# A change to a kernel

A Trainium2 kernel in raw Bass. Each change is traced through the code before it is run; then its result is given, and at the end why.

## The inputs

From the reference program:

~~~python
kernel_name = 'mk_sandwich_d1_jaxref_r8_bac0d4'
_drawn_inputs = setup_inputs
def setup_inputs(seed: int=0):
    np.random.seed(seed)
    _w = jnp.asarray
    def _L0_attn_setup():
        import jax, jax.numpy as jnp
        import numpy as np
        import math
        B, L, D, H = (2, 256, 128, 16)
        def _log_sparse_mask(L):
            m = np.zeros((L, L), dtype=bool)
            for i in range(L):
                for k in range(int(math.log2(i + 1)) + 1):
                    j = i - 2 ** k
                    if j >= 0:
                        m[i, j] = True
                m[i, i] = True
            return m
        key = jax.random.key(seed)
        ks = jax.random.split(key, 9)
        s = 0.02
        return {'x': jax.random.normal(ks[0], (B, L, D), dtype=jnp.float32), 'Wq': jax.random.normal(ks[1], (D, D), dtype=jnp.float32) * s, 'bq': jnp.zeros((D,), dtype=jnp.float32), 'Wk': jax.random.normal(ks[2], (D, D), dtype=jnp.float32) * s, 'bk': jnp.zeros((D,), dtype=jnp.float32), 'Wv': jax.random.normal(ks[3], (D, D), dtype=jnp.float32) * s, 'bv': jnp.zeros((D,), dtype=jnp.float32), 'Wo': jax.random.normal(ks[4], (D, D), dtype=jnp.float32) * s, 'bo': jnp.zeros((D,), dtype=jnp.float32)}
    _L0_attn_in = _L0_attn_setup()
    def _L0_ffn_setup():
        import jax, jax.numpy as jnp
        import numpy as np
        import math
        BETA = 0.9
        THRESHOLD = 1.0
        NUM_STEPS = 5
        ALPHA = 2.0
        @jax.custom_vjp
        def spike_fn(u):
            return (u > 0).astype(u.dtype)
        def _spike_fwd(u):
            return (spike_fn(u), u)
        def _spike_bwd(u, g):
            s = jnp.pi / 2.0 * ALPHA * u
            return (g * (ALPHA / 2.0) / (1.0 + s * s),)
        spike_fn.defvjp(_spike_fwd, _spike_bwd)
        key = jax.random.key(seed)
        k1, k2, k3 = jax.random.split(key, 3)
        n_embd = 128
        x = jax.random.normal(k1, (4, 256, n_embd), dtype=jnp.float32)
        W_fc = jax.random.normal(k2, (4 * n_embd, n_embd), dtype=jnp.float32) / math.sqrt(n_embd)
        W_proj = jax.random.normal(k3, (n_embd, 4 * n_embd), dtype=jnp.float32) / math.sqrt(4 * n_embd)
        return {'x': x, 'W_fc': W_fc, 'W_proj': W_proj}
    _L0_ffn_in = _L0_ffn_setup()
    _d = {'L0_attn_x': _L0_attn_in['x'], 'L0_attn_Wq': _L0_attn_in['Wq'], 'L0_attn_bq': _L0_attn_in['bq'], 'L0_attn_Wk': _L0_attn_in['Wk'], 'L0_attn_bk': _L0_attn_in['bk'], 'L0_attn_Wv': _L0_attn_in['Wv'], 'L0_attn_bv': _L0_attn_in['bv'], 'L0_attn_Wo': _L0_attn_in['Wo'], 'L0_attn_bo': _L0_attn_in['bo'], 'L0_ffn_W_fc': _L0_ffn_in['W_fc'], 'L0_ffn_W_proj': _L0_ffn_in['W_proj']}
    _x0 = _d['L0_attn_x']
    _d['L0_attn_x'] = jax.random.normal(jax.random.fold_in(jax.random.key(seed), 1), (4, 1024, 128), dtype=_x0.dtype)
    del _x0
    return _d
def setup_inputs(seed=0):
    import zlib
    import numpy as np
    out = dict(_drawn_inputs(seed))
    spreads = {'L0_attn_bq': (0.0, 0.8),
     'L0_attn_bk': (0.0, 0.8),
     'L0_attn_bv': (0.0, 0.1),
     'L0_attn_bo': (0.0, 0.1)}
    factors = {'L0_attn_Wq': 8.0, 'L0_attn_Wk': 8.0}
    for name, (base, spread) in spreads.items():
        noise = np.random.default_rng([zlib.crc32(name.encode()), seed]).standard_normal(out[name].shape)
        drawn = base * np.exp(spread * noise) if base else spread * noise
        out[name] = jnp.asarray(drawn.astype(out[name].dtype))
    for name, factor in factors.items():
        out[name] = (out[name] * factor).astype(out[name].dtype)
    return out
~~~

## The kernel

This version passes the check below.

~~~python
from contextlib import ExitStack
import numpy as np
import concourse.bass as bass
from concourse import mybir
F32 = mybir.dt.float32
F32R = mybir.dt.float32r
ALU = mybir.AluOpType
ACT = mybir.ActivationFunctionType
AX = mybir.AxisListType
BETA, THRESHOLD, STEPS = 0.9, 1.0, 5
EPS = 1e-5
P = 128
PE_ORDER = [
    ("values", 0, 0), ("attention", -1, 1), ("scores", 0, 0), ("scores", 0, 1), ("scores", 0, 2),
    ("turn ff", -1, 0), ("up", -1, 0), ("down", -1, 0), ("turn in", 1, 0), ("turn in", 1, 1),
    ("queries", 1, 0), ("keys", 1, 0), ("turn ff", -1, 1), ("up", -1, 1), ("down", -1, 1),
    ("spread", 0, 0), ("spread", 0, 1), ("attention", 0, 0)]
ACT_ORDER = [
    ("values", 0, 0), ("attention", -1, 1), ("norm mid", -1, 0), ("norm ff", -1, 0),
    ("norm mid", -1, 1), ("turned ff", -1, 0), ("hidden", -1, 0), ("exp", 0, 0),
    ("outputs", -1, 0), ("norm in", 1, 0), ("norm in", 1, 1), ("turned in", 1, 0),
    ("turned in", 1, 1), ("norm ff", -1, 1), ("queries, keys", 1, 0), ("turned ff", -1, 1),
    ("high parts", 0, 0), ("hidden", -1, 1), ("outputs", -1, 1), ("norm out", -1, 0),
    ("norm out", -1, 1), ("attention", 0, 0)]
DVE_ORDER = [
    ("products", 0, 0), ("moments mid", -1, 0), ("products", 0, 1), ("moments ff", -1, 0),
    ("products", 0, 2), ("moments mid", -1, 1), ("moments in", 1, 0), ("moments in", 1, 1),
    ("max and shift", 0, 0), ("moments ff", -1, 1), ("sum of v", 0, 0), ("inverse", 0, 0),
    ("spikes", -1, 0), ("moments out", -1, 0), ("weights * v", 0, 0), ("spikes", -1, 1),
    ("moments out", -1, 1), ("weights * v", 0, 1)]
POOL_ORDER = [
    ("rsqrt mid", -1, 0), ("residual", -1, 0), ("rsqrt ff", -1, 0), ("rsqrt mid", -1, 1),
    ("residual", -1, 1), ("rsqrt in", 1, 0), ("rsqrt in", 1, 1), ("differences", 0, 0),
    ("rsqrt ff", -1, 1), ("normalise", 0, 0), ("low parts", 0, 0), ("rsqrt out", -1, 0),
    ("final", -1, 0), ("merge", 0, 0), ("rsqrt out", -1, 1), ("final", -1, 1), ("merge", 0, 1)]
BANKS = {"values": 2, "queries": 2, "keys": 2, "turn in": 1, "turn ff": 1, "attention": 1,
         "up": 4, "down": 1}
X_ORDER = [(stage, lag, part, BANKS[stage]) for stage, lag, part in PE_ORDER if stage in BANKS]
def spikes_of(y):
    y = np.float32(y)
    mem, spikes = np.float32(0), 0
    for _ in range(STEPS):
        reset = np.float32(mem - np.float32(THRESHOLD) > 0)
        mem = np.float32(np.float32(np.float32(BETA) * mem) + y) - reset * np.float32(THRESHOLD)
        spikes += int(mem - np.float32(THRESHOLD) > 0)
    return spikes
def spike_thresholds():
    found = []
    for n in range(STEPS):
        low, high = np.float32(0), np.float32(2 * THRESHOLD)
        while np.nextafter(low, high) < high:
            middle = np.float32((low + high) / 2)
            if middle in (low, high):
                middle = np.nextafter(low, high)
            low, high = (middle, high) if spikes_of(middle) <= n else (low, middle)
        found.append(float(low))
    return found
def log_sparse_block(nc, x, wq_t, bq, wk_t, bk, wv_t, bv, wo_t, bo, wfc_t, wproj_t, out):
    B, L, D = x.shape
    H = 16
    HD = D // H
    FF = wfc_t.shape[1]
    FB = FF // P
    TB = L // P
    HALF = L // 2
    OFFSETS = [0] + [1 << k for k in range(L.bit_length() - 1)]
    NK = len(OFFSETS)
    SLOTS = NK + 1
    BASE = NK
    PAD = OFFSETS[-1]
    SCALE = 1.0 / float(np.sqrt(HD))
    GROUPS = [range(g, min(g + 4, NK)) for g in range(0, NK, 4)]
    PAIRS = [(k, k + 1) for k in range(0, NK - 1, 2)]
    THRESHOLDS = spike_thresholds()
    SPREADS = []
    for h in range(2):
        t0, t1 = h * TB // 2, (h + 1) * TB // 2
        SPREADS.append([(pair, t, 2) for pair in PAIRS for t in range(t0, t1, 2)]
                       + [((NK - 1,), t, 2) for t in range(t0, t1, 2) if t * P >= PAD]
                       + [((BASE,), t0, TB // 2)])
    NW = 3
    NX = 2
    S0, NS = len(SPREADS[0]), len(SPREADS[0]) + len(SPREADS[1])
    assert D == P and L == 1024 and NS % NW == 0 and SLOTS * P == 3 * 512
    x_rows = x.rearrange("b (i p) d -> b p i d", p=P)
    out_rows = out.rearrange("b (i p) d -> b p i d", p=P)
    ctx = ExitStack()
    with ctx:
        def sb(name, shape, dt=F32):
            return ctx.enter_context(nc.sbuf_tensor(name, shape, dt))
        def pb(name, shape, dt=F32):
            return ctx.enter_context(nc.psum_tensor(name, shape, dt))
        def sem(name):
            return ctx.enter_context(nc.semaphore(name))
        wq_sb, wk_sb, wv_sb, wo_sb = (sb(n, [P, D]) for n in ("wq_sb", "wk_sb", "wv_sb", "wo_sb"))
        wfc_sb = sb("wfc_sb", [P, FF])
        wproj_sb = sb("wproj_sb", [P, FB, D])
        bias_cols = sb("bias_cols", [P, 3])
        bo_row = sb("bo_row", [P, D])
        bo_hi, bo_lo = sb("bo_hi", [P, D], F32R), sb("bo_lo", [P, D], F32R)
        first_row = sb("first_row", [P, P])
        first_row_r = sb("first_row_r", [P, P], F32R)
        ident = sb("ident", [P, P])
        head_sum = sb("head_sum", [P, 2, 32])
        spread = sb("spread", [P, TB, P])
        spread_r = sb("spread_r", [P, TB, P], F32R)
        neg_half = sb("neg_half", [P, TB])
        x_all = sb("x_all", [P, B, TB, D])
        xn_in, xn_ff = sb("xn_in", [P, TB, D]), sb("xn_ff", [P, TB, D])
        xnT_in, xnT_ff = sb("xnT_in", [P, L]), sb("xnT_ff", [P, L])
        qT, kT = sb("qT", [P, L]), sb("kT", [P, L])
        vT = sb("vT", [P, PAD + L])
        v_parts = sb("v_parts", [P, 2])
        v_total = sb("v_total", [P, 1])
        qk = sb("qk", [P, NK, L])
        wv = sb("wv", [P, NK, L])
        s_max, s_sum, z_inv = sb("s_max", [P, P]), sb("s_sum", [P, P]), sb("z_inv", [P, P])
        es = sb("es", [P, SLOTS, P])
        wt = sb("wt", [P, SLOTS, P])
        wt_hi, wt_lo = sb("wt_hi", [P, SLOTS, P], F32R), sb("wt_lo", [P, SLOTS, P], F32R)
        attn = sb("attn", [P, TB, D])
        hid = sb("hid", [P, FB, L])
        y_sb = sb("y_sb", [P, TB, D])
        spikes = sb("spikes", [P, TB, D])
        LN = ("in", "mid", "ff", "out")
        sums = {n: sb(f"sums_{n}", [P, TB, 6]) for n in LN}
        mom = {n: sb(f"mom_{n}", [P, TB, 2]) for n in LN}
        neg_mean = {n: sb(f"neg_mean_{n}", [P, TB]) for n in LN}
        var_eps = {n: sb(f"var_eps_{n}", [P, TB]) for n in LN}
        rstd = {n: sb(f"rstd_{n}", [P, TB]) for n in LN}
        shift = {n: sb(f"shift_{n}", [P, TB]) for n in LN}
        scores = pb("scores", [P, SLOTS, P])
        wbank = [pb(f"wbank{i}", [P, 512]) for i in range(NW)]
        xbank = [pb(f"xbank{i}", [P, 512]) for i in range(NX)]
        NG = len(GROUPS)
        MERGES = [(0, 2, 2), (4, 6, 4), (0, 4, 4), (0, 8, 5)]
        NM = len(MERGES)
        NLOADS = 9
        def first(b):
            return isinstance(b, int) and b == 0
        def fill(stage, b, h=0):
            at = [(name, half) for name, _, half, _ in X_ORDER].index((stage, h))
            step = b - X_ORDER[at][1]
            def banks(it, upto):
                return sum(n for _, lag, _, n in X_ORDER[:upto] if 0 <= it + lag < B)
            if isinstance(step, int):
                return sum(banks(it, len(X_ORDER)) for it in range(-1, step)) + banks(step, at)
            whole = banks(1, len(X_ORDER))
            return (step - 1) * whole + sum(banks(it, len(X_ORDER)) for it in (-1, 0)) + banks(1, at)
        def fill_bank(stage, b, h=0):
            lag = next(lag for name, lag, half, _ in X_ORDER if (name, half) == (stage, h))
            return fill(stage, b if isinstance(b, int) else 1 + lag, h) % NX
        def run(engine, order, stages):
            for it in range(-1, B + 1):
                for stage, lag, part in order:
                    if 0 <= it + lag < B:
                        stages[stage](it + lag, part)
        def per_slot(row):
            return row.unsqueeze(1).to_broadcast([P, NK, P])
        def rows_of(bank):
            return xbank[bank][:, :].rearrange("p (i d) -> p i d", d=D)
        def half_rows(h):
            return slice(4 * h, 4 * h + 4)
        def two_offsets(tokens, step):
            partitions, run = tokens.ap
            return bass.AP(tensor=tokens.tensor, offset=tokens.offset,
                           ap=[list(partitions), [step, 2], list(run)])
        weights_in, bo_in, x_in, stored = sem("weights_in"), sem("bo_in"), sem("x_in"), sem("stored")
        pool_set, dve_set = sem("pool_set"), sem("dve_set")
        ln_sums = {n: sem(f"ln_sums_{n}") for n in LN}
        ln_mom = {n: sem(f"ln_mom_{n}") for n in LN}
        ln_var = {n: sem(f"ln_var_{n}") for n in LN}
        ln_rstd = {n: sem(f"ln_rstd_{n}") for n in LN}
        ln_shift = {n: sem(f"ln_shift_{n}") for n in LN}
        ln_done = {n: sem(f"ln_done_{n}") for n in LN}
        x_filled, x_emptied = sem("x_filled"), sem("x_emptied")
        hid_ready = sem("hid_ready")
        v_summed = sem("v_summed")
        qk_ready = sem("qk_ready")
        scores_ready = sem("scores_ready")
        max_ready, shifted, exp_ready = sem("max_ready"), sem("shifted"), sem("exp_ready")
        sum_ready, z_ready, inv_ready = sem("sum_ready"), sem("z_ready"), sem("inv_ready")
        diff_ready, wt_ready = sem("diff_ready"), sem("wt_ready")
        hi_ready, lo_ready = sem("hi_ready"), sem("lo_ready")
        spread_ready = sem("spread_ready")
        wv_ready = sem("wv_ready")
        merged = sem("merged")
        x1_ready, out_ready = sem("x1_ready"), sem("out_ready")
        spike_step = sem("spike_step")
        block = ctx.enter_context(nc.Block())
        @block.sync
        def _(sp):
            def load_x(b):
                sp.dma_start(x_all[:, b, :, :], x_rows[b, :, :, :]).then_inc(x_in, 16)
            load_x(0)
            loads = [(wq_sb[:, :], wq_t), (wk_sb[:, :], wk_t), (bias_cols[:, 0:1], bq),
                     (bias_cols[:, 1:2], bk), (bias_cols[:, 2:3], bv), (wv_sb[:, :], wv_t),
                     (wo_sb[:, :], wo_t), (wfc_sb[:, :], wfc_t),
                     (wproj_sb[:, :, :], wproj_t.rearrange("(f p) d -> p f d", p=P))]
            assert len(loads) == NLOADS
            for dst, src in loads:
                sp.dma_start(dst, src).then_inc(weights_in, 16)
            sp.wait_ge(pool_set, 1)
            sp.dma_start(bo_row[0:1, :], bo).then_inc(bo_in, 16)
            for b in range(1, B):
                sp.wait_ge(x_in, 16 * b)
                load_x(b)
            for b in range(B):
                for h in range(2):
                    sp.wait_ge(out_ready, 2 * b + h + 1)
                    sp.dma_start(out_rows[b, :, half_rows(h), :], x_all[:, b, half_rows(h), :])\
                        .then_inc(stored, 16)
            sp.wait_ge(stored, 16 * 2 * B)
        @block.gpsimd
        def _(pool):
            g = nc.gpsimd
            g.memset(bo_row[:, :], 0.0).then_inc(pool_set, 1)
            g.memset(ident[:, :], 0.0)
            g.memset(first_row[:, :], 0.0)
            g.memset(head_sum[:, :, :], 1.0)
            g.memset(spread[:, :, :], 0.0)
            g.memset(neg_half[:, :], -0.5).then_inc(pool_set, 1)
            pool.wait_ge(pool_set, 2)
            g.affine_select(out=ident[:, :], in_=ident[:, :], compare_op=ALU.not_equal, fill=1.0,
                            base=0, pattern=[[-1, P]], channel_multiplier=1)
            g.affine_select(out=first_row[:, :], in_=first_row[:, :], compare_op=ALU.not_equal,
                            fill=1.0, base=0, pattern=[[0, P]], channel_multiplier=1)
            g.affine_select(out=head_sum[:, :, :], in_=head_sum[:, :, :], compare_op=ALU.is_ge,
                            fill=0.0, base=0, pattern=[[HD * H, 2], [-HD, 2 * H]],
                            channel_multiplier=1).then_inc(pool_set, 1)
            pool.wait_ge(pool_set, 3)
            g.affine_select(out=head_sum[:, :, :], in_=head_sum[:, :, :], compare_op=ALU.is_ge,
                            fill=0.0, base=HD - 1, pattern=[[-HD * H, 2], [HD, 2 * H]],
                            channel_multiplier=-1)
            for t in range(TB):
                part = spread[:, t, :].rearrange("p (h d) -> p h d", d=HD)
                last = g.affine_select(out=part, in_=part, compare_op=ALU.not_equal, fill=1.0,
                                       base=-H * t, pattern=[[-1, H], [0, HD]], channel_multiplier=1)
            last.then_inc(pool_set, 1)
            def rsqrt(n, b, h):
                pool.wait_ge(ln_var[n], 2 * b + h + 1)
                if not first(b):
                    pool.wait_ge(ln_done[n], 2 * b + h - 1)
                r = half_rows(h)
                g.tensor_tensor(out=rstd[n][:, r], in0=var_eps[n][:, r], in1=neg_half[:, r],
                                op=ALU.pow).then_inc(ln_rstd[n], 1)
                pool.wait_ge(ln_rstd[n], 2 * b + h + 1)
                g.tensor_tensor(out=shift[n][:, r], in0=neg_mean[n][:, r], in1=rstd[n][:, r],
                                op=ALU.mult).then_inc(ln_shift[n], 1)
            def differences(b, h):
                pool.wait_ge(exp_ready, b + 1)
                if not first(b):
                    pool.wait_ge(lo_ready, b)
                g.tensor_tensor(out=wt[:, 0:NK, :], in0=es[:, 0:NK, :], in1=per_slot(es[:, BASE, :]),
                                op=ALU.subtract).then_inc(diff_ready, 1)
            def normalise(b, h):
                pool.wait_ge(inv_ready, b + 1)
                pool.wait_ge(diff_ready, b + 1)
                g.tensor_tensor(out=wt[:, BASE, :], in0=es[:, BASE, :], in1=z_inv[:, :], op=ALU.mult)
                g.tensor_tensor(out=wt[:, 0:NK, :], in0=wt[:, 0:NK, :], in1=per_slot(z_inv[:, :]),
                                op=ALU.mult).then_inc(wt_ready, 1)
            def low_parts(b, h):
                pool.wait_ge(hi_ready, b + 1)
                if not first(b):
                    pool.wait_ge(spread_ready, NS * b)
                g.tensor_tensor(out=wt_lo[:, :, :], in0=wt[:, :, :], in1=wt_hi[:, :, :].bitcast(F32),
                                op=ALU.subtract).then_inc(lo_ready, 1)
            def merge(b, h):
                tok = slice(h * HALF, (h + 1) * HALF)
                for n, (into, other, pairs) in enumerate(MERGES):
                    pool.wait_ge(wv_ready, NS * b + S0 * h + 2 * pairs)
                    if n >= 2:
                        pool.wait_ge(merged, NM * (2 * b + h) + n)
                    g.tensor_tensor(out=wv[:, into:into + 2, tok], in0=wv[:, into:into + 2, tok],
                                    in1=wv[:, other:other + 2, tok], op=ALU.add).then_inc(merged, 1)
            def residual(b, h):
                pool.wait_ge(ln_done["mid"], 2 * b + h + 1)
                r = half_rows(h)
                g.tensor_tensor(out=x_all[:, b, r, :], in0=x_all[:, b, r, :], in1=attn[:, r, :],
                                op=ALU.add).then_inc(x1_ready, 1)
            def final(b, h):
                pool.wait_ge(ln_done["out"], 2 * b + h + 1)
                r = half_rows(h)
                g.tensor_tensor(out=x_all[:, b, r, :], in0=x_all[:, b, r, :], in1=spikes[:, r, :],
                                op=ALU.add).then_inc(out_ready, 1)
            run(pool, POOL_ORDER, {
                "differences": differences, "normalise": normalise, "low parts": low_parts,
                "merge": merge, "residual": residual, "final": final,
                "rsqrt in": lambda b, h: rsqrt("in", b, h), "rsqrt mid": lambda b, h: rsqrt("mid", b, h),
                "rsqrt ff": lambda b, h: rsqrt("ff", b, h), "rsqrt out": lambda b, h: rsqrt("out", b, h)})
        @block.scalar
        def _(act):
            s = nc.scalar
            def empty(stage, b, h, n, dst, func=ACT.Identity, **more):
                act.wait_ge(x_filled, fill(stage, b, h) + n + 1)
                bank = (fill_bank(stage, b, h) + n) % NX
                src = rows_of(bank) if len(dst.shape) == 3 else xbank[bank][:, :]
                s.activation(dst, src, func, **more).then_inc(x_emptied, 1)
            def norm(n, b, h, src, dst):
                act.wait_ge(ln_shift[n], 2 * b + h + 1)
                for i in range(4 * h, 4 * h + 4):
                    row = s.activation(dst[:, i, :], src[:, i, :], ACT.Identity,
                                       bias=shift[n][:, i:i + 1], scale=rstd[n][:, i:i + 1])
                row.then_inc(ln_done[n], 1)
            def norm_in(b, h):
                if not first(b):
                    act.wait_ge(x_filled, fill("turn in", b - 1, h) + 1)
                norm("in", b, h, x_all[:, b, :, :], xn_in)
            def norm_ff(b, h):
                if not first(b):
                    act.wait_ge(x_filled, fill("turn ff", b - 1, h) + 1)
                norm("ff", b, h, x_all[:, b, :, :], xn_ff)
            def turned_in(b, h):
                if not first(b):
                    act.wait_ge(x_filled, fill("values", b - 1) + 2)
                empty("turn in", b, h, 0, xnT_in[:, h * HALF:(h + 1) * HALF])
            def turned_ff(b, h):
                if not first(b):
                    act.wait_ge(x_filled, fill("up", b - 1, h) + FB)
                empty("turn ff", b, h, 0, xnT_ff[:, h * HALF:(h + 1) * HALF])
            def queries_keys(b, h):
                if not first(b):
                    act.wait_ge(qk_ready, NG * b)
                for c, (stage, dst) in enumerate((("queries", qT), ("keys", kT))):
                    for n in range(2):
                        empty(stage, b, 0, n, dst[:, n * HALF:(n + 1) * HALF],
                              bias=bias_cols[:, c:c + 1])
            def values(b, h):
                if not first(b):
                    act.wait_ge(wv_ready, NS * b)
                for n in range(2):
                    empty("values", b, 0, n, vT[:, PAD + n * HALF:PAD + (n + 1) * HALF],
                          bias=bias_cols[:, 2:3], accum_out=v_parts[:, n:n + 1])
            def exponent(b, h):
                act.wait_ge(shifted, b + 1)
                s.activation(es[:, :, :], es[:, :, :], ACT.Exp, scale=SCALE).then_inc(exp_ready, 1)
            def high_parts(b, h):
                act.wait_ge(wt_ready, b + 1)
                if not first(b):
                    act.wait_ge(spread_ready, NS * b)
                s.activation(wt_hi[:, :, :], wt[:, :, :], ACT.Identity).then_inc(hi_ready, 1)
            def attention_rows(b, h):
                if not first(b):
                    act.wait_ge(x1_ready, 2 * b + h - 1)
                empty("attention", b, h, 0, attn[:, half_rows(h), :])
            def hidden(b, h):
                if not first(b):
                    act.wait_ge(x_filled, fill("down", b - 1, h) + 1)
                part = [hid[:, f, h * HALF:(h + 1) * HALF] for f in range(FB)]
                for f in range(FB + 1):
                    if f < FB:
                        empty("up", b, h, f, part[f], ACT.Relu)
                    if f >= 1:
                        act.wait_ge(x_emptied, fill("up", b, h) + f)
                        s.activation(part[f - 1], part[f - 1], ACT.Square).then_inc(hid_ready, 1)
            def outputs(b, h):
                if not first(b):
                    act.wait_ge(spike_step, STEPS * (2 * b + h - 1))
                empty("down", b, h, 0, y_sb[:, half_rows(h), :])
            act.wait_ge(weights_in, 16 * NLOADS)
            run(act, ACT_ORDER, {
                "values": values, "queries, keys": queries_keys, "turned in": turned_in,
                "turned ff": turned_ff, "norm in": norm_in, "norm ff": norm_ff,
                "norm mid": lambda b, h: norm("mid", b, h, attn, attn),
                "norm out": lambda b, h: norm("out", b, h, spikes, spikes),
                "exp": exponent, "high parts": high_parts, "attention": attention_rows,
                "hidden": hidden, "outputs": outputs})
        @block.vector
        def _(dve):
            v = nc.vector
            def moments(n, b, h, src, eps):
                at, r = 2 * b + h + 1, half_rows(h)
                if not first(b):
                    dve.wait_ge(ln_mom[n], at - 2)
                for i in range(4 * h, 4 * h + 4):
                    last = v.bn_stats(sums[n][:, i, :], src[:, i, :])
                last.then_inc(ln_sums[n], 1)
                dve.wait_ge(ln_sums[n], at)
                if not first(b):
                    dve.wait_ge(ln_var[n], at - 2)
                for i in range(4 * h, 4 * h + 4):
                    last = v.bn_aggr(mom[n][:, i, :], sums[n][:, i, :])
                last.then_inc(ln_mom[n], 1)
                dve.wait_ge(ln_mom[n], at)
                if not first(b):
                    dve.wait_ge(ln_shift[n], at - 2)
                v.tensor_scalar(neg_mean[n][:, r], mom[n][:, r, 0], -1.0, None, ALU.mult)
                v.tensor_scalar(var_eps[n][:, r], mom[n][:, r, 1], eps, None, ALU.add)\
                    .then_inc(ln_var[n], 1)
            def products(b, g):
                if g == 0:
                    dve.wait_ge(x_emptied, fill("keys", b) + 2)
                if not first(b):
                    dve.wait_ge(scores_ready, NG * (b - 1) + g + 1)
                for k in GROUPS[g]:
                    o = OFFSETS[k]
                    last = v.tensor_tensor(out=qk[:, k, o:L], in0=qT[:, o:L], in1=kT[:, 0:L - o],
                                           op=ALU.mult)
                last.then_inc(qk_ready, 1)
            def shift_scores(b, h):
                dve.wait_ge(scores_ready, NG * b + NG)
                v.tensor_reduce(s_max[:, :], scores[:, :, :].rearrange("p k t -> p t k"), AX.X,
                                ALU.max).then_inc(max_ready, 1)
                dve.wait_ge(max_ready, b + 1)
                if not first(b):
                    dve.wait_ge(wt_ready, b)
                v.tensor_tensor(out=es[:, :, :], in0=scores[:, :, :],
                                in1=s_max[:, :].unsqueeze(1).to_broadcast([P, SLOTS, P]),
                                op=ALU.subtract).then_inc(shifted, 1)
            def inverse(b, h):
                dve.wait_ge(exp_ready, b + 1)
                v.tensor_reduce(s_sum[:, :], es[:, 0:NK, :].rearrange("p k t -> p t k"), AX.X,
                                ALU.add).then_inc(sum_ready, 1)
                dve.wait_ge(sum_ready, b + 1)
                v.scalar_tensor_tensor(out=s_sum[:, :], in0=es[:, BASE, :], scalar=float(L - NK),
                                       in1=s_sum[:, :], op0=ALU.mult, op1=ALU.add).then_inc(z_ready, 1)
                dve.wait_ge(z_ready, b + 1)
                if not first(b):
                    dve.wait_ge(wt_ready, b)
                v.reciprocal(z_inv[:, :], s_sum[:, :]).then_inc(inv_ready, 1)
            def value_total(b, h):
                dve.wait_ge(x_emptied, fill("values", b) + 2)
                v.tensor_tensor(out=v_total[:, :], in0=v_parts[:, 0:1], in1=v_parts[:, 1:2],
                                op=ALU.add).then_inc(v_summed, 1)
            def weighted_values(b, h):
                dve.wait_ge(x_emptied, fill("values", b) + 2)
                if not first(b):
                    dve.wait_ge(x_filled, fill("attention", b - 1, h) + 1)
                done = NS * b + S0 * h
                for n, (slots, t0, blocks) in enumerate(SPREADS[h]):
                    dve.wait_ge(spread_ready, done + n + 1)
                    lo, hi = t0 * P, (t0 + blocks) * P
                    k, bank = slots[0], wbank[(S0 * h + n) % NW]
                    if len(slots) == 2:
                        back = vT[:, PAD + lo - OFFSETS[k]:PAD + hi - OFFSETS[k]]
                        both = two_offsets(back, OFFSETS[k] - OFFSETS[k + 1])
                        last = v.tensor_tensor(out=wv[:, k:k + 2, lo:hi],
                                               in0=bank[:, :].rearrange("p (k t) -> p k t", k=2),
                                               in1=both, op=ALU.mult)
                    elif k != BASE:
                        last = v.tensor_tensor(out=wv[:, k, lo:hi], in0=bank[:, 0:hi - lo],
                                               in1=vT[:, PAD + lo - OFFSETS[k]:PAD + hi - OFFSETS[k]],
                                               op=ALU.mult)
                    elif lo < PAD:
                        dve.wait_ge(v_summed, b + 1)
                        last = v.tensor_scalar(wv[:, NK - 1, lo:hi], bank[:, :], v_total[:, 0:1], None,
                                               ALU.mult)
                    else:
                        dve.wait_ge(wv_ready, done + n)
                        last = v.scalar_tensor_tensor(out=wv[:, NK - 1, lo:hi], in0=bank[:, :],
                                                      scalar=v_total[:, 0:1], in1=wv[:, NK - 1, lo:hi],
                                                      op0=ALU.mult, op1=ALU.add)
                    last.then_inc(wv_ready, 1)
            def count_spikes(b, h):
                if not first(b):
                    dve.wait_ge(out_ready, 2 * b + h - 1)
                dve.wait_ge(x_emptied, fill("down", b, h) + 1)
                y, c = y_sb[:, half_rows(h), :], spikes[:, half_rows(h), :]
                for n, threshold in enumerate(THRESHOLDS):
                    if n == 0:
                        last = v.tensor_scalar(c, y, threshold, None, ALU.is_gt)
                    else:
                        dve.wait_ge(spike_step, STEPS * (2 * b + h) + n)
                        last = v.scalar_tensor_tensor(out=c, in0=y, scalar=threshold, in1=c,
                                                      op0=ALU.is_gt, op1=ALU.add)
                    last.then_inc(spike_step, 1)
            def mid_moments(b, h):
                dve.wait_ge(x_emptied, fill("attention", b, h) + 1)
                moments("mid", b, h, attn, EPS)
            def ff_moments(b, h):
                dve.wait_ge(x1_ready, 2 * b + h + 1)
                moments("ff", b, h, x_all[:, b, :, :], EPS)
            def in_moments(b, h):
                dve.wait_ge(x_in, 16 * (b + 1))
                moments("in", b, h, x_all[:, b, :, :], EPS)
            def out_moments(b, h):
                dve.wait_ge(spike_step, STEPS * (2 * b + h + 1))
                moments("out", b, h, spikes, EPS * STEPS ** 2)
            v.memset(vT[:, 0:PAD], 0.0)
            for k in range(1, NK):
                v.memset(qk[:, k, 0:OFFSETS[k]], 0.0)
            v.memset(scores[:, BASE, :], 0.0).then_inc(dve_set, 1)
            dve.wait_ge(pool_set, 4)
            dve.wait_ge(bo_in, 16)
            v.tensor_copy(spread_r[:, :, :], spread[:, :, :])
            v.tensor_copy(first_row_r[:, :], first_row[:, :])
            v.tensor_copy(bo_hi[:, :], bo_row[:, :]).then_inc(dve_set, 1)
            dve.wait_ge(dve_set, 2)
            v.tensor_tensor(out=bo_lo[:, :], in0=bo_row[:, :], in1=bo_hi[:, :].bitcast(F32),
                            op=ALU.subtract).then_inc(dve_set, 1)
            run(dve, DVE_ORDER, {
                "products": products, "max and shift": shift_scores, "sum of v": value_total,
                "inverse": inverse, "weights * v": weighted_values, "spikes": count_spikes,
                "moments in": in_moments, "moments mid": mid_moments, "moments ff": ff_moments,
                "moments out": out_moments})
        @block.tensor
        def _(pe):
            t = nc.tensor
            def bank_for(stage, b, h, n):
                at = fill(stage, b, h) + n - NX + 1
                if not isinstance(at, int) or at >= 1:
                    pe.wait_ge(x_emptied, at)
                return (fill_bank(stage, b, h) + n) % NX
            def turn(stage, norm, b, h, src):
                pe.wait_ge(ln_done[norm], 2 * b + h + 1)
                bank = xbank[bank_for(stage, b, h, 0)]
                for i in range(4):
                    last = t.transpose(bank[:, i * P:(i + 1) * P], src[:, 4 * h + i, :], ident[:, :])
                last.then_inc(x_filled, 1)
            def project(stage, w, b):
                pe.wait_ge(x_emptied, fill("turn in", b, 1) + 1)
                for n in range(2):
                    bank = xbank[bank_for(stage, b, 0, n)]
                    t.matmul(bank[:, :], w[:, :], xnT_in[:, n * HALF:(n + 1) * HALF], start=True,
                             stop=True).then_inc(x_filled, 1)
            def score(b, g):
                pe.wait_ge(qk_ready, NG * b + g + 1)
                if not first(b) and g == 0:
                    pe.wait_ge(shifted, b)
                k0, k1 = GROUPS[g][0], GROUPS[g][-1] + 1
                for half in range(2):
                    for j in range(4):
                        tok = (2 * j + half) * P
                        last = t.matmul(scores[32 * j:32 * j + 32, k0:k1, :], head_sum[:, half, :],
                                        qk[:, k0:k1, tok:tok + P], start=half == 0, stop=half == 1)
                last.then_inc(scores_ready, 1)
            def spread_weights(b, h):
                pe.wait_ge(hi_ready, b + 1)
                pe.wait_ge(lo_ready, b + 1)
                for i, (slots, t0, blocks) in enumerate(SPREADS[h]):
                    n = S0 * h + i
                    if not first(b) or n >= NW:
                        pe.wait_ge(wv_ready, NS * b + n - NW + 1)
                    ks = slice(slots[0], slots[-1] + 1)
                    bank = wbank[n % NW][:, 0:len(slots) * blocks * P]\
                        .rearrange("p (k t) -> p k t", k=len(slots))
                    for i in range(blocks):
                        for part, start in ((wt_hi, True), (wt_lo, False)):
                            last = t.matmul(bank[:, :, i * P:(i + 1) * P], spread_r[:, t0 + i, :],
                                            part[:, ks, :], start=start, stop=not start)
                    last.then_inc(spread_ready, 1)
            def attention_out(b, h):
                bank = bank_for("attention", b, h, 0)
                for part, start in ((bo_hi, True), (bo_lo, False)):
                    t.matmul(rows_of(bank), first_row_r[:, :],
                             part[:, :].unsqueeze(1).to_broadcast([P, 4, D]), start=start, stop=False)
                pe.wait_ge(merged, NM * (2 * b + h + 1))
                pe.wait_ge(wv_ready, NS * b + (NS if h else S0))
                for i in range(4):
                    tok = (4 * h + i) * P
                    for k in (0, 1, NK - 1):
                        last = t.matmul(xbank[bank][:, i * P:(i + 1) * P], wv[:, k, tok:tok + P],
                                        wo_sb[:, :], start=False, stop=i == 3 and k == NK - 1)
                last.then_inc(x_filled, 1)
            def feed_forward_up(b, h):
                pe.wait_ge(x_emptied, fill("turn ff", b, h) + 1)
                for f in range(FB):
                    bank = xbank[bank_for("up", b, h, f)]
                    t.matmul(bank[:, :], wfc_sb[:, f * P:(f + 1) * P],
                             xnT_ff[:, h * HALF:(h + 1) * HALF], start=True, stop=True)\
                        .then_inc(x_filled, 1)
            def feed_forward_down(b, h):
                bank = xbank[bank_for("down", b, h, 0)]
                pe.wait_ge(hid_ready, FB * (2 * b + h + 1))
                for i in range(4):
                    tok = (4 * h + i) * P
                    for f in range(FB):
                        last = t.matmul(bank[:, i * P:(i + 1) * P], hid[:, f, tok:tok + P],
                                        wproj_sb[:, f, :], start=f == 0, stop=f == FB - 1)
                last.then_inc(x_filled, 1)
            pe.wait_ge(pool_set, 4)
            pe.wait_ge(weights_in, 16 * NLOADS)
            pe.wait_ge(dve_set, 3)
            run(pe, PE_ORDER, {
                "values": lambda b, h: project("values", wv_sb, b),
                "queries": lambda b, h: project("queries", wq_sb, b),
                "keys": lambda b, h: project("keys", wk_sb, b),
                "turn in": lambda b, h: turn("turn in", "in", b, h, xn_in),
                "turn ff": lambda b, h: turn("turn ff", "ff", b, h, xn_ff),
                "scores": score, "spread": spread_weights, "attention": attention_out,
                "up": feed_forward_up, "down": feed_forward_down})
def kernel(L0_attn_x, L0_attn_Wq, L0_attn_bq, L0_attn_Wk, L0_attn_bk, L0_attn_Wv, L0_attn_bv,
           L0_attn_Wo, L0_attn_bo, L0_ffn_W_fc, L0_ffn_W_proj):
    import concourse.bacc as bacc
    from concourse.bass_utils import run_bass_kernel_spmd
    col = lambda a: np.asarray(a).reshape(-1, 1)
    laid = {
        "x": np.asarray(L0_attn_x),
        "wq_t": np.asarray(L0_attn_Wq).T, "bq": col(L0_attn_bq),
        "wk_t": np.asarray(L0_attn_Wk).T, "bk": col(L0_attn_bk),
        "wv_t": np.asarray(L0_attn_Wv).T, "bv": col(L0_attn_bv),
        "wo_t": np.asarray(L0_attn_Wo).T, "bo": np.asarray(L0_attn_bo).reshape(1, -1),
        "wfc_t": np.asarray(L0_ffn_W_fc).T, "wproj_t": np.asarray(L0_ffn_W_proj).T,
    }
    laid = {n: np.ascontiguousarray(a) for n, a in laid.items()}
    nc = bacc.Bacc("TRN2", target_bir_lowering=False, num_devices=1)
    args = [nc.dram_tensor(n, a.shape, F32, kind="ExternalInput").ap() for n, a in laid.items()]
    out = nc.dram_tensor("out", laid["x"].shape, F32, kind="ExternalOutput").ap()
    log_sparse_block(nc, *args, out)
    result = run_bass_kernel_spmd(nc, [laid], core_ids=[0])
    return result.results[0]["out"]
~~~

## The check

Each version is built for the chip and then run in the instruction-level simulator with its race detector on. The run must end, and the outputs must be finite and agree with the reference within bounds. A version can fail by a data race, a semaphore race, a deadlock, NaN or inf, wrong values, a read of memory that it has not written, or a refusal by the build. The simulator fills memory that was never written with NaN and refuses most reads of bytes that still belong to an earlier tile.

## Change 1, to the kernel above

~~~diff
--- before.py
+++ after.py
@@ -20,18 +20,18 @@
     ("norm mid", -1, 1), ("turned ff", -1, 0), ("hidden", -1, 0), ("exp", 0, 0),
     ("outputs", -1, 0), ("norm in", 1, 0), ("norm in", 1, 1), ("turned in", 1, 0),
     ("turned in", 1, 1), ("norm ff", -1, 1), ("queries, keys", 1, 0), ("turned ff", -1, 1),
-    ("high parts", 0, 0), ("hidden", -1, 1), ("outputs", -1, 1), ("norm out", -1, 0),
+    ("rounded", 0, 0), ("rounded", 0, 1), ("hidden", -1, 1), ("outputs", -1, 1), ("norm out", -1, 0),
     ("norm out", -1, 1), ("attention", 0, 0)]
 DVE_ORDER = [
     ("products", 0, 0), ("moments mid", -1, 0), ("products", 0, 1), ("moments ff", -1, 0),
     ("products", 0, 2), ("moments mid", -1, 1), ("moments in", 1, 0), ("moments in", 1, 1),
     ("max and shift", 0, 0), ("moments ff", -1, 1), ("sum of v", 0, 0), ("inverse", 0, 0),
-    ("spikes", -1, 0), ("moments out", -1, 0), ("weights * v", 0, 0), ("spikes", -1, 1),
+    ("spikes", -1, 0), ("moments out", -1, 0), ("rests", 0, 0), ("weights * v", 0, 0), ("spikes", -1, 1),
     ("moments out", -1, 1), ("weights * v", 0, 1)]
 POOL_ORDER = [
     ("rsqrt mid", -1, 0), ("residual", -1, 0), ("rsqrt ff", -1, 0), ("rsqrt mid", -1, 1),
     ("residual", -1, 1), ("rsqrt in", 1, 0), ("rsqrt in", 1, 1), ("differences", 0, 0),
-    ("rsqrt ff", -1, 1), ("normalise", 0, 0), ("low parts", 0, 0), ("rsqrt out", -1, 0),
+    ("rsqrt ff", -1, 1), ("normalise", 0, 0), ("rests", 0, 1), ("rsqrt out", -1, 0),
     ("final", -1, 0), ("merge", 0, 0), ("rsqrt out", -1, 1), ("final", -1, 1), ("merge", 0, 1)]
 BANKS = {"values": 2, "queries": 2, "keys": 2, "turn in": 1, "turn ff": 1, "attention": 1,
          "up": 4, "down": 1}
@@ -102,8 +102,8 @@
         first_row_r = sb("first_row_r", [P, P], F32R)
         ident = sb("ident", [P, P])
         head_sum = sb("head_sum", [P, 2, 32])
-        spread = sb("spread", [P, TB, P])
-        spread_r = sb("spread_r", [P, TB, P], F32R)
+        spread = sb("spread", [P, TB // 2, P])
+        spread_r = sb("spread_r", [P, TB // 2, P], F32R)
         neg_half = sb("neg_half", [P, TB])
         x_all = sb("x_all", [P, B, TB, D])
         xn_in, xn_ff = sb("xn_in", [P, TB, D]), sb("xn_ff", [P, TB, D])
@@ -117,7 +117,7 @@
         s_max, s_sum, z_inv = sb("s_max", [P, P]), sb("s_sum", [P, P]), sb("z_inv", [P, P])
         es = sb("es", [P, SLOTS, P])
         wt = sb("wt", [P, SLOTS, P])
-        wt_hi, wt_lo = sb("wt_hi", [P, SLOTS, P], F32R), sb("wt_lo", [P, SLOTS, P], F32R)
+        wt_parts = sb("wt_parts", [P, 2, SLOTS, P], F32R)
         attn = sb("attn", [P, TB, D])
         hid = sb("hid", [P, FB, L])
         y_sb = sb("y_sb", [P, TB, D])
@@ -159,6 +159,12 @@
             return row.unsqueeze(1).to_broadcast([P, NK, P])
         def rows_of(bank):
             return xbank[bank][:, :].rearrange("p (i d) -> p i d", d=D)
+        def packed_rows(packed, h):
+            return packed[h * P // 2:(h + 1) * P // 2, :, :]
+        def rounded_rows(h):
+            return wt_parts[h * P // 2:(h + 1) * P // 2, h, :, :]
+        def rest_rows(h):
+            return wt_parts[(1 - h) * P // 2:(2 - h) * P // 2, h, :, :]
         def half_rows(h):
             return slice(4 * h, 4 * h + 4)
         def two_offsets(tokens, step):
@@ -181,7 +187,8 @@
         max_ready, shifted, exp_ready = sem("max_ready"), sem("shifted"), sem("exp_ready")
         sum_ready, z_ready, inv_ready = sem("sum_ready"), sem("z_ready"), sem("inv_ready")
         diff_ready, wt_ready = sem("diff_ready"), sem("wt_ready")
-        hi_ready, lo_ready = sem("hi_ready"), sem("lo_ready")
+        hi_ready = sem("hi_ready")
+        lo_ready = [sem("lo_ready_0"), sem("lo_ready_1")]
         spread_ready = sem("spread_ready")
         wv_ready = sem("wv_ready")
         merged = sem("merged")
@@ -232,10 +239,12 @@
             g.affine_select(out=head_sum[:, :, :], in_=head_sum[:, :, :], compare_op=ALU.is_ge,
                             fill=0.0, base=HD - 1, pattern=[[-HD * H, 2], [HD, 2 * H]],
                             channel_multiplier=-1)
-            for t in range(TB):
+            for t in range(TB // 2):
                 part = spread[:, t, :].rearrange("p (h d) -> p h d", d=HD)
-                last = g.affine_select(out=part, in_=part, compare_op=ALU.not_equal, fill=1.0,
-                                       base=-H * t, pattern=[[-1, H], [0, HD]], channel_multiplier=1)
+                for half in range(2):
+                    last = g.affine_select(out=part, in_=part, compare_op=ALU.not_equal, fill=1.0,
+                                           base=-H * t - half * P // 2, pattern=[[-1, H], [0, HD]],
+                                           channel_multiplier=1)
             last.then_inc(pool_set, 1)
             def rsqrt(n, b, h):
                 pool.wait_ge(ln_var[n], 2 * b + h + 1)
@@ -250,7 +259,8 @@
             def differences(b, h):
                 pool.wait_ge(exp_ready, b + 1)
                 if not first(b):
-                    pool.wait_ge(lo_ready, b)
+                    pool.wait_ge(lo_ready[0], b)
+                    pool.wait_ge(lo_ready[1], b)
                 g.tensor_tensor(out=wt[:, 0:NK, :], in0=es[:, 0:NK, :], in1=per_slot(es[:, BASE, :]),
                                 op=ALU.subtract).then_inc(diff_ready, 1)
             def normalise(b, h):
@@ -260,11 +270,12 @@
                 g.tensor_tensor(out=wt[:, 0:NK, :], in0=wt[:, 0:NK, :], in1=per_slot(z_inv[:, :]),
                                 op=ALU.mult).then_inc(wt_ready, 1)
             def low_parts(b, h):
-                pool.wait_ge(hi_ready, b + 1)
-                if not first(b):
-                    pool.wait_ge(spread_ready, NS * b)
-                g.tensor_tensor(out=wt_lo[:, :, :], in0=wt[:, :, :], in1=wt_hi[:, :, :].bitcast(F32),
-                                op=ALU.subtract).then_inc(lo_ready, 1)
+                pool.wait_ge(hi_ready, 2 * b + h + 1)
+                if not first(b):
+                    pool.wait_ge(spread_ready, NS * (b - 1) + (NS if h else S0))
+                g.tensor_tensor(out=rest_rows(h), in0=packed_rows(wt, h),
+                                in1=rounded_rows(h).bitcast(F32),
+                                op=ALU.subtract).then_inc(lo_ready[h], 1)
             def merge(b, h):
                 tok = slice(h * HALF, (h + 1) * HALF)
                 for n, (into, other, pairs) in enumerate(MERGES):
@@ -284,7 +295,7 @@
                 g.tensor_tensor(out=x_all[:, b, r, :], in0=x_all[:, b, r, :], in1=spikes[:, r, :],
                                 op=ALU.add).then_inc(out_ready, 1)
             run(pool, POOL_ORDER, {
-                "differences": differences, "normalise": normalise, "low parts": low_parts,
+                "differences": differences, "normalise": normalise, "rests": low_parts,
                 "merge": merge, "residual": residual, "final": final,
                 "rsqrt in": lambda b, h: rsqrt("in", b, h), "rsqrt mid": lambda b, h: rsqrt("mid", b, h),
                 "rsqrt ff": lambda b, h: rsqrt("ff", b, h), "rsqrt out": lambda b, h: rsqrt("out", b, h)})
@@ -337,8 +348,8 @@
             def high_parts(b, h):
                 act.wait_ge(wt_ready, b + 1)
                 if not first(b):
-                    act.wait_ge(spread_ready, NS * b)
-                s.activation(wt_hi[:, :, :], wt[:, :, :], ACT.Identity).then_inc(hi_ready, 1)
+                    act.wait_ge(spread_ready, NS * (b - 1) + (NS if h else S0))
+                s.activation(rounded_rows(h), packed_rows(wt, h), ACT.Identity).then_inc(hi_ready, 1)
             def attention_rows(b, h):
                 if not first(b):
                     act.wait_ge(x1_ready, 2 * b + h - 1)
@@ -363,7 +374,7 @@
                 "turned ff": turned_ff, "norm in": norm_in, "norm ff": norm_ff,
                 "norm mid": lambda b, h: norm("mid", b, h, attn, attn),
                 "norm out": lambda b, h: norm("out", b, h, spikes, spikes),
-                "exp": exponent, "high parts": high_parts, "attention": attention_rows,
+                "exp": exponent, "rounded": high_parts, "attention": attention_rows,
                 "hidden": hidden, "outputs": outputs})
         @block.vector
         def _(dve):
@@ -418,6 +429,13 @@
                 if not first(b):
                     dve.wait_ge(wt_ready, b)
                 v.reciprocal(z_inv[:, :], s_sum[:, :]).then_inc(inv_ready, 1)
+            def low_parts(b, h):
+                dve.wait_ge(hi_ready, 2 * b + h + 1)
+                if not first(b):
+                    dve.wait_ge(spread_ready, NS * (b - 1) + (NS if h else S0))
+                v.tensor_tensor(out=rest_rows(h), in0=packed_rows(wt, h),
+                                in1=rounded_rows(h).bitcast(F32),
+                                op=ALU.subtract).then_inc(lo_ready[h], 1)
             def value_total(b, h):
                 dve.wait_ge(x_emptied, fill("values", b) + 2)
                 v.tensor_tensor(out=v_total[:, :], in0=v_parts[:, 0:1], in1=v_parts[:, 1:2],
@@ -490,7 +508,7 @@
                             op=ALU.subtract).then_inc(dve_set, 1)
             run(dve, DVE_ORDER, {
                 "products": products, "max and shift": shift_scores, "sum of v": value_total,
-                "inverse": inverse, "weights * v": weighted_values, "spikes": count_spikes,
+                "inverse": inverse, "rests": low_parts, "weights * v": weighted_values, "spikes": count_spikes,
                 "moments in": in_moments, "moments mid": mid_moments, "moments ff": ff_moments,
                 "moments out": out_moments})
         @block.tensor
@@ -525,8 +543,8 @@
                                         qk[:, k0:k1, tok:tok + P], start=half == 0, stop=half == 1)
                 last.then_inc(scores_ready, 1)
             def spread_weights(b, h):
-                pe.wait_ge(hi_ready, b + 1)
-                pe.wait_ge(lo_ready, b + 1)
+                pe.wait_ge(hi_ready, 2 * b + h + 1)
+                pe.wait_ge(lo_ready[h], b + 1)
                 for i, (slots, t0, blocks) in enumerate(SPREADS[h]):
                     n = S0 * h + i
                     if not first(b) or n >= NW:
@@ -535,9 +553,9 @@
                     bank = wbank[n % NW][:, 0:len(slots) * blocks * P]\
                         .rearrange("p (k t) -> p k t", k=len(slots))
                     for i in range(blocks):
-                        for part, start in ((wt_hi, True), (wt_lo, False)):
-                            last = t.matmul(bank[:, :, i * P:(i + 1) * P], spread_r[:, t0 + i, :],
-                                            part[:, ks, :], start=start, stop=not start)
+                        last = t.matmul(bank[:, :, i * P:(i + 1) * P],
+                                        spread_r[:, (t0 + i) % (TB // 2), :],
+                                        wt_parts[:, h, ks, :], start=True, stop=True)
                     last.then_inc(spread_ready, 1)
             def attention_out(b, h):
                 bank = bank_for("attention", b, h, 0)
~~~

### Trace

1. The diff, hunk by hunk.
- ACT_ORDER: one "high parts" becomes "rounded" (0,0) and (0,1). DVE_ORDER gains "rests" (0,0) before "weights * v" (0,0). POOL_ORDER: "low parts" becomes "rests" (0,1).
- `spread` and `spread_r` shrink to [P, 4, P]. `wt_hi` and `wt_lo` become `wt_parts` [P, 2, SLOTS, P], the same bytes.
- New slicers `packed_rows`, `rounded_rows`, `rest_rows`. `lo_ready` becomes two semaphores.
- Pool set-up: the fill loop runs t = 0..3 with an inner `for half in range(2)` on the same `part`.
- `differences` waits on both `lo_ready`. Pool `low_parts`, ACT `high_parts` and a new DVE `low_parts` work by half.
- PE: waits by half, and one matmul per block, from `wt_parts[:, h, ks, :]` with `spread_r[:, (t0 + i) % 4, :]`.

2. Constants. L = 1024 gives 11 offsets (0, 1, 2 ... 512), so NK = 11, SLOTS = 12, PAD = 512. SPREADS[0] has 5 pairs × 2 + 0 + 1 = 11 entries. SPREADS[1] has 10 + 2 + 1 = 13. S0 = 11, NS = 24, divisible by 3.

3. Do the halves hold the right rows? `score` writes block 2j + half, head g, at partition 32j + 16·half + g = 16·block + g. Blocks 0..3 are partitions 0–63 and blocks 4..7 are 64–127, which is `packed_rows(wt, h)`. `rounded_rows(0)` is plane 0, rows 0–63, and `rest_rows(0)` is plane 0, rows 64–127. For h = 1 the rounded rows are 64–127 and the rest rows 0–63 of plane 1. Both planes are completely written before PE reads all 128 rows.

4. Does one matmul give high plus low? The fill value is p − g − 16t − 64·half, and it puts ones at rows 16t + g and 64 + 16t + g. Block 5 (h = 1) uses t = 1: rows 80 + g (rounded) and 16 + g (rest). Their sum is head g's weight. For t0 = 4, blocks = 4 (the BASE entry), t runs 0, 1, 2, 3. The arithmetic is right, and `start=True, stop=True` needs no accumulation, so the cleared `has_written` bits of neighbouring columns do no harm.

5. Set-up loop, first trip. The new lines are `for half in range(2): last = g.affine_select(out=part, in_=part, ...)`. At t = 0, half = 0 reads and writes `spread[:, 0, :]` on all 128 partitions. At half = 1 the next Pool instruction reads and writes the same 512 bytes per partition. What orders the second read after the first write? The first carries no `then_inc`, and no `pool.wait_ge` stands between them. `last.then_inc(pool_set, 1)` comes once, after t = 3, half = 1.

6. Might program order be enough on Pool? The Trainium skill's GPSIMD page says that completion gates only what waits on the instruction's semaphore and does not hold back the next Pool instruction. It states stale bytes for partitions that a different core wrote; here each core reads its own partitions, so the values may well come out right on a chip. It gives no guarantee that would serve as a recorded order, though. The code around it shows how such pairs are handled: the zero memset of `spread` is followed by `pool.wait_ge(pool_set, 2)`, and the two selects on `head_sum` have `pool.wait_ge(pool_set, 3)` between them. `merge` waits on its own `merged`, and `rsqrt` on its own `ln_rstd`. The former fill loop touched a distinct t each trip and needed none.

7. The middle trip t = 2 and the last, t = 3, repeat this: four pairs, each a read after write and a write after write on the same bytes, in every schedule. No line closes it. This is an unordered same-memory access at kernel start.

8. Reader of `spread`: DVE waits `pool_set, 4`, raised by the last select only. The memsets before `pool_set` 2 rest on the same single increment by the last instruction of a run, so this count stays 4 and is consistent. It says nothing about the inner pair.

9. `hi_ready` counts. ACT raises it at 2b + 1 (h = 0) and 2b + 2 (h = 1), on one in-order queue. DVE waits 2b + 1, Pool waits 2b + 2, PE waits 2b + h + 1. For b = 0 these are 1, 2; for b = 3 they are 7, 8. Each `lo_ready[h]` has one producer, DVE for 0 and Pool for 1, and reaches b + 1. No mixing of producers.

10. Overwriting at b = 1, h = 0: ACT and DVE wait `spread_ready` ≥ 24·0 + 11 = 11, the end of the h = 0 matmuls of b = 0. For h = 1 the value is 24. At b = 3 they are 59 and 72. Plane 0 is read only by the h = 0 matmuls and by DVE's earlier rest, whose `lo_ready[0]` preceded those matmuls. This closes for both planes.

11. `wt` reuse: `differences(1)` waits both `lo_ready` ≥ 1. Each rest waits for its rounding, so all four readers are finished. The BASE slot is written later, in `normalise`, behind the same waits.

12. Operands. DVE `rests` reads two SBUF inputs both starting at partition 0, in the same quadrant, so the hang condition does not arise, and writes at 64. Pool reads at 64 and writes at 0. Starts 0 and 64 with 64 rows are quadrant-aligned. The GPSIMD page describes each core working on its native 16 partitions; whether a Pool output may sit in another half the Trainium skill does not say, which leaves a small chance of refusal.

13. Deadlock? DVE `rests` (0) waits ACT "rounded" (0,0), behind "queries, keys" (1) and "turned ff" (−1,1). Those need products (0) and moments ff (−1,1), both earlier in DVE_ORDER, and `wt_ready`, which needs `inverse`, also earlier. Pool `rests` (0,1) needs only ACT's second rounding. No cycle.

14. Weighing. Layout, counts, reuse and order of the main loop close. The unordered pair of in-place selects on `spread[:, t, :]` is certain on every schedule and comes in set-up, before any output; the Pool partition shift is only a possibility. The values would likely be right, so the failure expected is the race detector's report on `spread`.

Verdict before the run: it fails with a data race (chance of passing: 9 in 100).

### Result

The version failed with a data race.

~~~text
RaceCondition: Single-core race (core 0)
READ(spread) without proper synchronization with prior op WRITE(spread) which is Pool instruction #16, but this READ is only synchronized with Pool instructions through #14.
Prior Instruction I-105 :  PL TensorScalarAffineSelect out=[dt.float32@spread_set:[[512, 128], [1, 128]]] in=[R[Pool_val_1065353216_106], dt.float32@spread_set:[[512, 128], [1, 128]]] base=0 pattern=[[-1, 16], [0, 8]] channel_multiplier=1 compare_op=AluOpType.not_equal fill_value=nan 
Current Instruction I-108 :  PL TensorScalarAffineSelect out=[dt.float32@spread_set:[[512, 128], [1, 128]]] in=[R[Pool_val_1065353216_109], dt.float32@spread_set:[[512, 128], [1, 128]]] base=-64 pattern=[[-1, 16], [0, 8]] channel_multiplier=1 compare_op=AluOpType.not_equal fill_value=nan 
~~~

## Trying a fix

Step 5 found it. I-105, Pool instruction #16, is the `half = 0` select; I-108, with `base=-64`, is its `half = 1` partner, synchronized only through #14. The second pass over `spread` needs a counted wait on the first, which also raises the final `pool_set` count.

~~~diff
--- before.py
+++ after.py
@@ -240,11 +240,12 @@
                             fill=0.0, base=HD - 1, pattern=[[-HD * H, 2], [HD, 2 * H]],
                             channel_multiplier=-1)
-            for t in range(TB // 2):
-                part = spread[:, t, :].rearrange("p (h d) -> p h d", d=HD)
-                for half in range(2):
+            for half in range(2):
+                pool.wait_ge(pool_set, 3 + half)
+                for t in range(TB // 2):
+                    part = spread[:, t, :].rearrange("p (h d) -> p h d", d=HD)
                     last = g.affine_select(out=part, in_=part, compare_op=ALU.not_equal, fill=1.0,
                                            base=-H * t - half * P // 2, pattern=[[-1, H], [0, HD]],
                                            channel_multiplier=1)
-            last.then_inc(pool_set, 1)
+                last.then_inc(pool_set, 1)
             def rsqrt(n, b, h):
                 pool.wait_ge(ln_var[n], 2 * b + h + 1)
@@ -499,5 +500,5 @@
                 v.memset(qk[:, k, 0:OFFSETS[k]], 0.0)
             v.memset(scores[:, BASE, :], 0.0).then_inc(dve_set, 1)
-            dve.wait_ge(pool_set, 4)
+            dve.wait_ge(pool_set, 5)
             dve.wait_ge(bo_in, 16)
             v.tensor_copy(spread_r[:, :, :], spread[:, :, :])
@@ -587,5 +588,5 @@
                                         wproj_sb[:, f, :], start=f == 0, stop=f == FB - 1)
                 last.then_inc(x_filled, 1)
-            pe.wait_ge(pool_set, 4)
+            pe.wait_ge(pool_set, 5)
             pe.wait_ge(weights_in, 16 * NLOADS)
             pe.wait_ge(dve_set, 3)
~~~

All four first-half selects precede the increment to 4, and the second pass waits for 4 before touching `spread`. Its last select raises 5, the new count for DVE and PE; the waits on 1, 2 and 3 keep their meaning. No storage is added. The remaining risk is a hidden fault in the half-plane operands that start at partitions 0 and 64, but the reuse waits there close, so a pass is likely. Chance of passing: 88 in 100.

The patched version failed with a data race.

~~~text
RaceCondition: Serialization hazard (Pool instruction with Q7 core 0 reading SBUF partitions 64-79 then Pool instruction with Q7 core 4 reading SBUF partitions 64-79): the earlier instruction is Pool instruction #35 and engine Pool is only synchronized with Pool instructions through #34 when the current instruction issues; two Q7 cores both reading, or both writing, the same 16 SBUF partitions at the same time can corrupt data and hang the Pool engine (seen on trn2 hardware). Make the Pool engine wait for the earlier instruction's completion before it issues the current one.
Earlier instruction:
I-156 :  PL TensorTensor wait:S[hi_ready]>=2 out=[dt.float32r@wt_parts_set+1536:[[3072, 64], [1, 1536]]] in=[dt.float32@wt_set+98304:[[1536, 64], [1, 1536]], dt.float32@wt_parts_set+198144:[[3072, 64], [1, 1536]]] op=AluOpType.subtract  update:S[lo_ready_1]++1
Current instruction:
[cut]
~~~

### A second try, on top of the first

The first fault is gone: the report has moved from `spread` to I-156, Pool instruction #35, which the first one hid. I-156 is `low_parts(0, 1)`. `packed_rows(wt, 1)` and `rounded_rows(1)` start its operands at partition 64, so Q7 core 0, counted from that start, reads 64-79. A full-height Pool operand gives those partitions to core 4. The change's `("rests", 0, 1)` on Pool set this off. The current instruction is cut; at b = 0 the stages with lag -1 do not run, so it is likely `merge(0, 0)`, whose `wv_ready` wait does not cover #35. Before it, `hi_ready` already follows `normalise` through `wt_ready`. Pool must therefore wait for `lo_ready[h]` right after the subtraction, which also covers `rsqrt out` in later batches.

~~~diff
--- before.py
+++ after.py
@@ -278,4 +278,5 @@
                                 in1=rounded_rows(h).bitcast(F32),
                                 op=ALU.subtract).then_inc(lo_ready[h], 1)
+                pool.wait_ge(lo_ready[h], b + 1)
             def merge(b, h):
                 tok = slice(h * HALF, (h + 1) * HALF)
~~~

Pool alone raises `lo_ready[1]`, once per batch, so the wait for b + 1 names exactly this subtraction, and every later Pool instruction issues after it. Its own increment needs nothing later, so no cycle arises, and no count changes. The full-height instructions before it are finished by the `hi_ready` wait. What remains is a hidden fault in the main loop or its values; the traced layout and counts make that unlikely. Chance of passing: 88 in 100.

The patched version passed the check.

The run confirms that `pool.wait_ge(lo_ready[h], b + 1)` ends the Q7 report and that the two set-up passes are ordered; the patched version was not run on a chip. Both waits cure their faults and keep the change. Given up is Pool's overlap between `rests` and its next instruction. The wait for 3 at `half = 0` repeats one already made. Naming `merge(0, 0)` guesses at a left-out line.

## Why change 1 failed

For the selects, the race detector's rule decides: a later Pool read of the same bytes needs a semaphore wait that covers the Pool write, directly or through another engine, or an explicit drain of Pool between them. Before the change no such pair existed here, since each trip of the fill loop touched its own t.

Both selects start at partition 0, so each Q7 core rereads only partitions it wrote, while the GPSIMD page names stale bytes across different cores. Chip harm from this pair is unclear and not run.

The second fault has another rule, which the second message states: two Q7 cores must not both read, or both write, the same 16 partitions at the same time. It names corrupt data and a hang of the Pool engine, seen on trn2 hardware. Before the change, `low_parts` covered all 128 partitions from partition 0, so every core kept the partitions it has in the full-height instructions around it.

The trace in hindsight. The verdict was right. Step 5 decided it, and step 7's four pairs recount correctly.

Step 13's "needs only ACT's second rounding" passes over a line: in later batches Pool `rests` (0,1) also waits on `spread_ready` at NS * (b - 1) + NS, which is 24 for b = 1. ACT's second rounding waits for the same count before it runs, so that line adds no further need and there is still no cycle.

Step 12 feared a refusal of the Pool operands at 64 and 0. The build and the simulator accept them in the patched version, but the start at 64 carried a second fault. The "native 16 partitions" fit an operand that starts at partition 0; from a start at 64 the cores are counted anew. Step 14's claim that the "order of the main loop" closes is therefore false for Pool.

The patched version keeps the layout, the main loop's counts and the single matmul per block that steps 3, 4, 9 and 10 closed. Step 6's "may well come out right on a chip" was a guess and stays open.

To carry over. When a loop over distinct blocks on Pool gains an inner loop that updates the same block in place, look for an increment and a wait between the two visits. If that adds an increment, recount every consumer's wait on the same semaphore. When a Pool operand's start partition moves, recount which Q7 core serves which partitions. Where two cores could then both read, or both write, the same 16 partitions, order that instruction against its Pool neighbours, before it and after it.
